# A change to a kernel

A Trainium2 kernel in raw Bass. Each change is traced through the code before it is run; then its result is given, and at the end why.

## The inputs

From the reference program:

~~~python
kernel_name = 'mk_macaron_d2_jaxref_r4_62ea2a'
~~~

The reference program's inputs, by name, type and shape:

~~~text
L0_attn_x: float32 [2, 2048, 256]
L0_attn_Wq: float32 [256, 256]
L0_attn_Wk: float32 [256, 256]
L0_attn_Wv: float32 [256, 256]
L0_attn_Wo: float32 [256, 256]
L0_ffn_gate_w: float32 [2, 256]
L0_ffn_w1: float32 [2, 256, 1024]
L0_ffn_b1: float32 [2, 1024]
L0_ffn_w2: float32 [2, 1024, 256]
L0_ffn_b2: float32 [2, 256]
L0_ffn_sw1: float32 [256, 1024]
L0_ffn_sb1: float32 [1024]
L0_ffn_sw2: float32 [1024, 256]
L0_ffn_sb2: float32 [256]
L1_attn_W_qkv: float32 [256, 256]
L1_attn_W_o: float32 [256, 256]
L1_ffn_w_gate: float32 [704, 256]
L1_ffn_w_up: float32 [704, 256]
L1_ffn_w_down: float32 [256, 704]
~~~

## The kernel

This version passes the check below. Parts that the changes do not touch are left out, as marked.

~~~python
import itertools
from contextlib import ExitStack
import concourse.bass as bass
from concourse import mybir
F32 = mybir.dt.float32
F32R = mybir.dt.float32r
BF16 = mybir.dt.bfloat16
I32 = mybir.dt.int32
U32 = mybir.dt.uint32
ALU = mybir.AluOpType
ACT = mybir.ActivationFunctionType
AX = mybir.AxisListType
P = 128
# ... lines 14 to 27 left out
        self.up = (sem, by)
# ... lines 29 to 40 left out
def build_program(nc, A):
    x_in = A["L0_attn_x"]
    nb, L, D = x_in.shape
    T = nb * L // P
    TB = L // P
    KD = D // P
# ... lines 47 to 52 left out
    NH = 16
    DH = D // NH
    GT = 4
    G = T // GT
    GW = GT * P
    HPP = P // DH
    V1 = DH + 1
    VW = 32
    assert D == KD * P and KD == 2 and DH == 16 and L % GW == 0 and NE == 3 and C0 == 8
    with ExitStack() as ctx:
# ... lines 63 to 73 left out
        psum = ctx.enter_context(nc.psum_tensor("psum", [P, 8, 512], F32))
# ... lines 75 to 88 left out
        sc = Chain(ctx.enter_context(nc.semaphore("scalar_own")))
# ... lines 90 to 97 left out
        def normalise(e, t, out):
            return e.tensor_scalar(out, x[:, t, :], mv[:, t, 0:1], rstd[:, t:t + 1], ALU.subtract, ALU.mult)
# ... lines 100 to 210 left out
        def ffn0(tag):
            with ExitStack() as scope:
# ... lines 213 to 239 left out
                XT = ring_of_pairs(scope, f"xT{tag}", [P, KD, GW], 2)
# ... lines 241 to 248 left out
                before = sb(f"before_{tag}", [P, P], BF16, scope)
# ... lines 250 to 276 left out
                xn_ok, xturn, xhi, xlo = (event(n) for n in ("xn", "f0_xturn", "xhi", "f0_xlo"))
# ... lines 278 to 334 left out
                with nc.Block() as block:
# ... lines 336 to 381 left out
                    def _(e):
                        def transposes(p, i):
# ... lines 384 to 386 left out
                            if g is not None:
                                e.wait_ge(*xn_ok(g * GT + 2 * i + 2))
# ... lines 389 to 491 left out
                    def _(e):
                        def evacuate(p, i):
# ... lines 494 to 497 left out
                            e.activation(XT[p % 2][0][:, :, 2 * i * P:2 * (i + 1) * P],
                                         psum[:, 3, :].rearrange("p (k n) -> p k n", k=KD),
                                         ACT.Copy).then_inc(*xhi.up)
# ... lines 501 to 521 left out
                        def split_high(item, dst):
                            e.wait_ge(*raw_there(item))
                            e.activation(dst, raw(item)[:], ACT.Copy).then_inc(*split_hi.up)
                        def stage(k):
                            t = SF * GT + k
                            e.wait_ge(*nmr_ok(t // GT + 1 if tag == "a" else 1))
                            if k == 0:
                                e.wait_ge(*piece_ok(0, 4))
                                e.wait_ge(*piece_ok(0, 5))
                            if k >= GT:
                                e.wait_ge(*stage_out[k % GT](k // GT))
                            e.activation(YO[1][:, k % GT, :], x[:, t, :], ACT.Identity, bias=nmr[:, t:t + 1],
                                         scale=rstd[:, t:t + 1]).then_inc(*staged.up)
                        def normal(g, i):
# ... lines 536 to 541 left out
                            for j in range(2 * i, 2 * i + 2):
                                t = g * GT + j
                                e.activation(XG[p % 2][:, j, :], x[:, t, :], ACT.Identity, bias=nmr[:, t:t + 1],
                                             scale=rstd[:, t:t + 1]).then_inc(*xn_ok.up)
                        e.wait_ge(*turned(1))
                        e.activation(b1[:].rearrange("p e c -> p (e c)"), psum[:, 0, 0:NE * C0], ACT.Copy).then_inc(
# ... lines 548 to 584 left out
                    def _(e):
# ... lines 586 to 627 left out
                        def routes():
# ... lines 629 to 633 left out
                            e.tensor_scalar(q, cut[:, 3:4], float(GW), float(-GW), ALU.mult, ALU.add).then_inc(*dv.up())
                            small(e.tensor_scalar(more, cut[:, 3:4], float(-GW), float(T * P + GW), ALU.mult, ALU.add))
                            e.tensor_scalar(mixed_i[:], row_of, q, None, ALU.add).then_inc(*dv.up())
                            small(e.tensor_scalar(back[:], pos[:], high, more, ALU.is_lt, ALU.mult))
                            small(e.tensor_tensor(back[:], back[:], second[:], ALU.mult))
                            e.tensor_tensor(back_i[:], back[:], pos[:], ALU.add).then_inc(*route_ok.up)
# ... lines 640 to 645 left out
                        def split_low(item, dst, nth):
                            hi, lo = dst
                            e.wait_ge(*split_hi(nth))
# ... lines 649 to 654 left out
                        def others():
# ... lines 656 to 658 left out
                            e.tensor_tensor(other[:, 1, :], psum[:, 3, 0:D], other[:, 1, :], ALU.add).then_inc(*other_ok.up)
                        def finish(p, chosen):
# ... lines 661 to 666 left out
                            for j in range(GT // 2):
                                ps = psum[:, 4 + p % 2 * 2 + j, :]
                                if g is None:
                                    ex = 1 if r == G else chosen[r]
                                    e.tensor_tensor(YO[r % 2][:, 2 * j:2 * j + 2, :], ps.rearrange("p (t d) -> p t d", d=D),
                                                    other[:, ex, :].unsqueeze(1).to_broadcast([P, 2, D]),
                                                    ALU.add).then_inc(*done.up)
                                else:
                                    t = g * GT + 2 * j
                                    pair = x[:, t:t + 2, :].rearrange("p t d -> p (t d)")
                                    e.scalar_tensor_tensor(out=pair, in0=ps, scalar=0.5, in1=pair, op0=ALU.mult,
                                                           op1=ALU.add).then_inc(*done.up)
# ... lines 679 to 682 left out
                        def second_bias(i):
# ... lines 684 to 688 left out
                            else:
                                e.wait_ge(*b2_ok(i))
                                e.tensor_tensor(other[:], both, other[:], ALU.add).then_inc(*b2_ok.up)
                        def add_back(k):
# ... lines 693 to 696 left out
                            e.scalar_tensor_tensor(out=x[:, t, :], in0=YO[k // GT % 2][:, k % GT, :], scalar=0.5,
                                                   in1=x[:, t, :], op0=ALU.mult, op1=ALU.add).then_inc(*added.up)
# ... lines 699 to 767 left out
                    def _(e):
# ... lines 769 to 781 left out
                        def scatter(k):
                            e.wait_ge(*pos_ok(k + 1))
                            for g in groups_of(k):
                                e.wait_ge(*xn_ok(g * GT + GT))
# ... lines 786 to 813 left out
                        e.memset(before[:], 1.0).then_inc(*pl.up())
# ... lines 815 to 860 left out
                xn_ok.close(T)
# ... lines 862 to 897 left out
        def attn0():
            with ExitStack() as scope:
# ... lines 900 to 905 left out
                XN, XT = ring(scope, "axn", [P, D], 2), ring_of_pairs(scope, "axT", [P, D], 2)
                MN, QK = sb("amn", [P, 2, 2 * D], scope=scope), ring(scope, "aqk", [P, 2 * D], 4)
                V, QT = ring(scope, "av", [P, NH * V1 + VW - V1], 4), ring(scope, "aqT", [P, 2 * KD, P], 3)
                QE, AT = ring(scope, "aqe", [P, KD, 2, P], 2), ring(scope, "aat", [P, NH, P], 2)
                ST, DN = ring(scope, "ast", [P, KD, HPP, VW], 2), ring(scope, "adn", [P, 2, NH], 2)
# ... lines 911 to 914 left out
                gu = sb("gu_raw", [P, 2, C1, D], scope=scope)
                guq = ring(scope, "gu_q", [P, D], 2)
                dn = sb("dn_raw", [P, KD, H1], scope=scope)
# ... lines 918 to 923 stand in the diff
                w_turn, w_hi, w_lo, wq_sum, wq_ok = (event(f"a0_{n}") for n in ("w_turn", "w_hi", "w_lo", "wq_sum", "wq"))
                pool_ok, ones_ok = event("a0_masks"), event("a0_ones")
                xn_ok, xhi, proj, min_ok, exp_ok = (event(n) for n in ("xn", "xhi", "a0_proj", "a0_min", "a0_exp"))
                v_ok, qk_ok, qkturn, qt_ok, qe_ok = (event(f"a0_{n}") for n in ("v", "qk", "qkturn", "qt", "qe"))
                sc_ok, st_ok, kv_ok, po_ok = (event(f"a0_{n}") for n in ("sc", "st", "kv", "po"))
                at_vec, at_act, at_pool, pmask_ok = (event(f"a0_{n}") for n in ("at_vec", "at_act", "at_pool", "pmask"))
                os_ok, oturn, ao_ok, aohi, out_ok = (event(f"a0_{n}") for n in ("os", "oturn", "ao", "aohi", "out"))
                u_ok, misc_in, misc_free = event("a0_u"), event("a0_misc_in"), event("a0_misc_free")
# ... lines 932 to 953 left out
                misc_use = {}
                for n in range(T + 8):
                    if 0 <= n - 1 < T:
                        misc_use["x", n - 1] = len(misc_use)
                    for second in (False, True):
                        if second and 0 <= n - 7 < T:
                            misc_use["o", n - 7] = len(misc_use)
                        i = weights_at(n, second)
                        if i is not None and turned_at(i):
                            misc_use["w", i] = len(misc_use)
                def four(at, q):
                    return at.rearrange("p (k r i) n -> p k r i n", k=KD, r=NH // 4)[:, :, q]
                def stage(n, lag):
                    return 0 <= n - lag < T
                with nc.Block() as block:
# ... lines 969 to 984 left out
                    def _(e):
# ... lines 986 to 991 left out
                        def spare(key):
                            if misc_use[key]:
                                e.wait_ge(*misc_free(misc_use[key]))
# ... lines 995 to 1000 left out
                        def weights(n, second):
                            i = weights_at(n, second)
                            if i is None or not turned_at(i):
                                return
                            kind, a, c = turned_at(i)
                            rows = P if c < C1 - 1 else R1
                            if kind == "plain":
                                spare(("w", i))
                                e.wait_ge(*w_in[a](3))
                                turn_raw(misc, WRAW[a]).then_inc(*misc_in.up)
                            if kind == "chunk":
                                j = a * C1 + c
                                e.wait_ge(*wq_ok(j + 1))
                                spare(("w", i))
                                for k in range(KD):
                                    m = e.transpose(misc[:, k * P:k * P + rows],
                                                    guq[j % 2][0:rows, k * P:(k + 1) * P], ident[0:rows, 0:rows])
                                m.then_inc(*misc_in.up)
                            if kind == "down":
                                e.wait_ge(*wq_ok(2 * C1 + a + 1))
                                spare(("w", i))
                                e.transpose(misc[0:rows, 0:P], dnq[:, c * P:c * P + rows],
                                            ident[:]).then_inc(*misc_in.up)
                        def divide_turn(t):
                            e.wait_ge(*os_ok(t + 1))
                            e.wait_ge(*qt_ok(min(t + 3, T)))
                            if t + 2 >= T:
                                e.wait_ge(*ao_ok(t))
                            for q in range(NH // 4):
                                m = e.transpose(pqt[:, q * P:(q + 1) * P], OS[t % 2][:, q * P:(q + 1) * P], ident[:])
                            m.then_inc(*oturn.up)
                        def x_turn(t):
                            e.wait_ge(*xn_ok(t + 1))
                            spare(("x", t))
                            for k in range(KD):
                                m = e.transpose(misc[:, k * P:(k + 1) * P], XN[t % 2][:, k * P:(k + 1) * P], ident[:])
                            m.then_inc(*misc_in.up)
                        def output(t):
                            e.wait_ge(*misc_free(misc_use["o", t] + 1))
                            e.wait_ge(*v_ok(min(t + 6, T)))
                            if t + 5 >= T:
                                e.wait_ge(*u_ok(t))
                            split_product(pv[:, 0:D], AOT[t % 2], [w[:] for w in wo0T]).then_inc(*out_ok.up)
# ... lines 1044 to 1057 stand in the diff
                                r0 = h % 4 * VW
                                m = e.matmul(po[r0:r0 + VW, h // 4 * P:(h // 4 + 1) * P], v[:, h * V1:h * V1 + VW],
                                             at[:, h, :], start=False, stop=(h // 4 == NH // 4 - 1),
                                             skip_group_check=True, tile_position=(0, r0))
                            m.then_inc(*po_ok.up)
                        def running_sum(t):
                            for k in range(KD):
                                m = e.matmul(kv[:, k, :], QK[t % 4][:, D + k * P:D + (k + 1) * P],
                                             V[t % 4][:, k * HPP * V1:(k + 1) * HPP * V1],
                                             start=(t % TB == 0 and k == 0), stop=(t % TB == TB - 1),
                                             skip_group_check=True)
                            m.then_inc(*kv_ok.up)
                        def qk_turn(t):
                            e.wait_ge(*qk_ok(t + 1))
                            if t >= 3:
                                e.wait_ge(*ao_ok(t - 2))
# ... lines 1074 to 1102 stand in the diff
                            elif t:
                                e.wait_ge(*v_ok(t))
                            split_product(pv[:, 0:D], xt, [w[:, :, 2 * D:3 * D] for w in wqkv0T]).then_inc(*proj.up)
                        e.wait_ge(*ident_ok(1))
                        for i in range(4):
# ... lines 1108 to 1110 left out
                            turn_raw(pat[i % 2], WRAW[i % 2]).then_inc(*w_turn.up)
                        for n in range(T + 8):
                            if stage(n, 6):
                                divide_turn(n - 6)
                            if stage(n, 1):
# ... lines 1116 to 1121 stand in the diff
                            if stage(n, 5):
                                running_sum(n - 5)
                            if stage(n, 3):
                                qk_turn(n - 3)
                            if stage(n, 7):
                                t = n - 7
                                e.wait_ge(*ao_ok(t + 1))
                                spare(("o", t))
                                for k in range(KD):
# ... lines 1131 to 1143 stand in the diff
                            e.wait_ge(*misc_in(misc_use[key] + 1))
                        def weights(n, second):
                            i = weights_at(n, second)
                            if i is None or not turned_at(i):
                                return
                            kind, a, c = turned_at(i)
                            rows = P if c < C1 - 1 else R1
                            psk = misc.rearrange("p (k n) -> p k n", k=KD)
                            if kind == "plain":
                                turned(("w", i))
                                e.activation((wqkv1T, wo1T)[a][:], psk, ACT.Copy).then_inc(*misc_free.up)
                            if kind == "chunk":
                                turned(("w", i))
                                e.activation((wgT, wuT)[a][:, :, c * P:c * P + rows],
                                             misc[:, 0:KD * P].rearrange("p (k n) -> p k n", k=KD)[:, :, 0:rows],
                                             ACT.Copy).then_inc(*misc_free.up)
                            if kind == "down":
# ... lines 1161 to 1173 stand in the diff
                        for i in range(4):
                            out = wqkv0T[0][:, :, i * D:(i + 1) * D] if i < 3 else wo0T[0][:]
                            e.wait_ge(*w_turn(i + 1))
                            e.activation(out, pat[i % 2].rearrange("p (k n) -> p k n", k=KD),
                                         ACT.Copy).then_inc(*w_hi.up)
                        e.wait_ge(*ones_ok(1))
                        for n in range(T + 8):
                            if stage(n, 1):
                                t = n - 1
                                turned(("x", t))
# ... lines 1184 to 1189 stand in the diff
                                if t >= 2:
                                    e.wait_ge(*oturn(t - 1))
                                e.activation(OS[t % 2][:], po, ACT.Copy).then_inc(*os_ok.up)
                            weights(n, False)
                            if stage(n, 3):
# ... lines 1195 to 1198 left out
                                e.activation(QT[t % 3][:], pqt.rearrange("p (j n) -> p j n", n=P),
                                             ACT.Copy).then_inc(*qt_ok.up)
                            if stage(n, 7):
                                t = n - 7
                                turned(("o", t))
# ... lines 1204 to 1223 stand in the diff
                        def weights(n, second):
                            i = weights_at(n, second)
                            if i is None or not quantised_at(i):
                                return
                            a, c = quantised_at(i)
                            rows = P if c < C1 - 1 or a == 2 else R1
                            if a < 2:
                                e.wait_ge(*gu_in[a](2))
                                if a or c:
                                    e.wait_ge(*wq_ok(a * C1 + c))
                                q = Quantise(gu[0:rows, a, c, :], D, rows, qtmp, guq[c % 2][0:rows], wq_sum, wq_ok)
                            else:
                                e.wait_ge(*dn_in(1))
                                e.wait_ge(*wq_ok(CH + c))
                                q = Quantise(dn[:, c, :], H1, P, qtmp, dnq[:], wq_sum, wq_ok)
                            for step in range(7):
                                q.vector(e, step)
                        def divide(t):
                            pov, dnm = pqt.rearrange("p (h e) -> p h e", h=NH), DN[t % 2]
                            e.wait_ge(*oturn(t + 1))
                            e.tensor_scalar(dnm[:, 0, :], pov[:, :, DH], CLIP, None, ALU.max).then_inc(*dv.up())
                            e.wait_ge(*dv.now())
                            e.reciprocal(dnm[:, 1, :], dnm[:, 0, :]).then_inc(*dv.up())
                            e.wait_ge(*dv.now())
                            if t >= 2:
                                e.wait_ge(*misc_in(misc_use["o", t - 2] + 1))
                            e.tensor_tensor(AO[t % 2][:].rearrange("p (h e) -> p h e", h=NH), pov[:, :, 0:DH],
                                            dnm[:, 1, :].unsqueeze(2).to_broadcast([P, NH, DH]),
                                            ALU.mult).then_inc(*ao_ok.up)
                        def before(t):
                            st = ST[t % 2]
                            if t >= 2:
                                e.wait_ge(*po_ok(t - 1))
                            if t % TB == 0:
                                if t:
                                    e.wait_ge(*kv_ok(t))
                                e.memset(st[:], 0.0).then_inc(*st_ok.up)
                                return
                            e.wait_ge(*kv_ok(t))
# ... lines 1263 to 1274 stand in the diff
                            e.memset(v[:, NH * V1:], 0.0)
                            e.memset(v[:, 0:NH * V1].rearrange("p (h e) -> p h e", e=V1)[:, :, DH:V1], 1.0)
                        for st in ST:
# ... lines 1278 to 1281 left out
                        for i in range(4):
                            hi, lo = ([w[:, :, i * D:(i + 1) * D] for w in wqkv0T] if i < 3 else [w[:] for w in wo0T])
                            e.wait_ge(*w_hi(i + 1))
                            e.tensor_tensor(lo, pat[i % 2].rearrange("p (k n) -> p k n", k=KD), hi.bitcast(F32),
                                            ALU.subtract).then_inc(*w_lo.up)
                        e.wait_ge(*pool_ok(1))
                        e.tensor_reduce(pmask[:], hmask[:].rearrange("p (a i) n -> p i n a", i=2), AX.X,
                                        ALU.max).then_inc(*pmask_ok.up)
# ... lines 1290 to 1314 stand in the diff
                                e.wait_ge(*aohi(t + 1))
                                e.tensor_tensor(lo[:], misc[:, 0:D], hi[:].bitcast(F32),
# ... lines 1317 to 1340 stand in the diff
                            i = weights_at(n, second)
                            if i is None or not quantised_at(i - 1):
                                return
                            a, c = quantised_at(i - 1)
                            rows = P if c < C1 - 1 or a == 2 else R1
                            if a < 2:
                                j = a * C1 + c
                                e.wait_ge(*wq_sum(j + 1))
                                if j >= 2:
                                    e.wait_ge(*misc_in(misc_use["w", 7 + 2 * (j - 2)] + 1))
                                Quantise(gu[0:rows, a, c, :], D, rows, qtmp, guq[c % 2][0:rows], wq_sum, wq_ok).gpsimd(e)
                            else:
                                e.wait_ge(*wq_sum(CH + c + 1))
# ... lines 1354 to 1362 stand in the diff
                        e.wait_ge(*pl.now())
                        e.affine_select(out=causal[:], in_=one[:, 0:P], compare_op=ALU.is_ge, fill=0.0, base=0,
                                        pattern=[[1, P]], channel_multiplier=-1)
                        e.affine_select(out=hmask[:], in_=one[:].rearrange("p (h n) -> p h n", h=HPP),
                                        compare_op=ALU.is_ge, fill=0.0, base=0, pattern=[[-DH, HPP], [0, P]],
                                        channel_multiplier=1).then_inc(*pl.up())
                        e.wait_ge(*pl.now())
                        e.affine_select(out=hmask[:], in_=hmask[:], compare_op=ALU.is_ge, fill=0.0, base=DH - 1,
                                        pattern=[[DH, HPP], [0, P]], channel_multiplier=-1).then_inc(*pool_ok.up)
                        e.wait_ge(*pool_ok(1))
                        e.wait_ge(*pmask_ok(1))
                        for n in range(T + 8):
                            weights(n, False)
                            if stage(n, 3):
# ... lines 1377 to 1391 stand in the diff
                std_ok.close(1)
        def ffn1(tag, store):
            with ExitStack() as scope:
                W1 = C1 * P
                XN, XQ = ring(scope, f"fxn{tag}", [P, D], 2), ring(scope, f"fxq{tag}", [P, D], 4)
                XT, SG = ring_of_pairs(scope, f"fxT{tag}", [P, D], 2), ring(scope, f"fsg{tag}", [P, H1], 2)
# ... lines 1398 to 1407 left out
                pg, pu, px, ph, po = psum[:, 0:2, :], psum[:, 2:4, :], psum[:, 4, :], psum[:, 5:7, :], psum[:, 7, :]
# ... lines 1409 to 1413 left out
                xn_ok, xsum, xq_ok, xturn, xhi = (event(f"f1_{n}") for n in ("xn", "xsum", "xq", "xturn", "xhi"))
# ... lines 1415 to 1422 left out
                def quantise_x(t):
                    return QuantiseMax(XN[t % 2][:], D, P, TMX[t % 2], XQ[t % 4][:], xsum, xq_ok).events(t, xy, xabs)
# ... lines 1425 to 1430 left out
                with nc.Block() as block:
                    @block.tensor
                    def _(e):
# ... lines 1434 to 1472 left out
                        def down_high(t):
                            if t:
                                e.wait_ge(*u_ok(t))
                            for c in range(C1):
                                for i in range(2):
                                    e.matmul(po[:, 0:D], HT[t % 2][0][:, c * P:(c + 1) * P], wd[i][:, c, :],
                                             start=(c == i == 0), stop=False)
                        def down_low(t):
                            e.wait_ge(*hlo(t + 1))
                            for c in range(C1):
                                d = e.matmul(po[:, 0:D], HT[t % 2][1][:, c * P:(c + 1) * P], wd[0][:, c, :], start=False,
# ... lines 1484 to 1518 left out
                    def _(e):
                        def normal(t):
                            if t >= 2:
                                e.wait_ge(*xsum(t - 1))
                            e.activation(XN[t % 2][:], x[:, t, :], ACT.Identity, bias=offset[:, t:t + 1],
                                         scale=rstd[:, t:t + 1]).then_inc(*xn_ok.up)
                        def high_x(t):
# ... lines 1526 to 1528 left out
                            e.activation(XT[t % 2][0][:], px[:, 0:D], ACT.Copy).then_inc(*xhi.up)
                        def low_x(t):
                            e.wait_ge(*xleft(t + 1))
                            e.activation(XT[t % 2][1][:], px[:, 0:D], ACT.Copy).then_inc(*xlo.up)
                        e.wait_ge(*stats_ok(0))
                        std_of(e, 0, T).then_inc(*std_ok.up)
                        e.activation(wg[0][:], wgT[:], ACT.Copy).then_inc(*whi_ok.up)
# ... lines 1536 to 1541 left out
                        e.activation(wu[0][:], wuT[:], ACT.Copy).then_inc(*whi_ok.up)
                        normal(3)
                        quantise_x(2).scalar(e)
                        e.activation(wd[0][:], wdT[:], ACT.Copy).then_inc(*whi_ok.up)
                        high_x(0)
                        low_x(0)
                        for t in range(T + LAG):
# ... lines 1549 to 1554 left out
                            if t >= LAG:
# ... lines 1556 to 1558 left out
                                e.activation(HT[m % 2][0][:], phf[:, 0:W1], ACT.Copy).then_inc(*hhi.up)
# ... lines 1560 to 1565 left out
                            if t >= LAG:
                                e.wait_ge(*hleft(m + 1))
                                e.activation(HT[m % 2][1][:], phf[:, 0:W1], ACT.Copy).then_inc(*hlo.up)
# ... lines 1569 to 1573 left out
                    def _(e):
                        def residual(t):
                            e.wait_ge(*down_ok(t + 1))
                            e.scalar_tensor_tensor(out=x[:, t, :], in0=po[:, 0:D], scalar=0.5, in1=x[:, t, :],
                                                   op0=ALU.mult, op1=ALU.add).then_inc(*u_ok.up)
# ... lines 1579 to 1581 left out
                        def step_x(t, i):
                            if i == 0:
                                e.wait_ge(*xn_ok(t + 1))
# ... lines 1585 to 1664 left out
        def attn1():
            with ExitStack() as scope:
                NPT = 3
                KR = NPT * DH
                KM = KR + 2
                HALF = 64
# ... lines 1671 to 1685 left out
                XN, XT = ring(scope, "sxn", [P, D], 2), sb("sxT", [P, KD, GW], scope=scope)
# ... lines 1687 to 1699 left out
                po = psum[:, 7, :]
# ... lines 1701 to 1704 left out
                xn_ok, part0 = event("a1_xn"), event("a1_part0")
                mx_ok, fill_ok, ones_in = event("a1_mx"), event("a1_fill"), event("a1_ones_in", 16)
                st_ok, exp_ok, pv_ok, ot_ok = (event(f"a1_{n}") for n in ("st", "exp", "pv", "ot"))
# ... lines 1708 to 1780 left out
                with nc.Block() as block:
                    @block.sync
                    def _(e):
# ... lines 1784 to 1789 left out
                        for what in plan():
# ... lines 1791 to 1797 left out
                            if kind == "stack":
# ... lines 1799 to 1806 left out
                                for dst, which in ((KS[n % 2], KEY), (QS[n % 2], QRY)):
                                    for j, part in enumerate(which):
                                        src = parts[part, g * HG * DH:(g + 1) * HG * DH, b * L:(b + 1) * L].rearrange(
                                            "(r i f) n -> i f r n", i=2, f=DH)[:, :, :, cols]
                                        for i in range(2):
                                            row = HALF * i + j * DH
                                            e.dma_start(dst[row:row + DH, :, cols].bitcast(F32), src[i]).then_inc(*stack_in[n % 2].up)
# ... lines 1814 to 1826 left out
                    def _(e):
# ... lines 1828 to 1831 left out
                        for what in plan():
                            kind, *at = what
                            if kind == "turn":
                                b, t = at
                                n, ps = b * TB + t, bank(what)
                                e.wait_ge(*xn_ok(n + 1))
# ... lines 1838 to 1856 left out
                            if kind == "max":
# ... lines 1858 to 1860 left out
                                rows = slice(HALF * a, HALF * a + KR)
# ... lines 1862 to 1864 left out
                                e.matmul(bank(what), QS[n % 2][rows, pr, q0:q0 + P],
                                         KS[n % 2][rows, pr, jc * GW:(jc + 1) * GW], start=True, stop=True,
                                         tile_position=(HALF * a, 0)).then_inc(*pm_in.up)
# ... lines 1868 to 1872 left out
                            if kind == "score":
# ... lines 1874 to 1876 left out
                                rows = slice(HALF * a, HALF * a + KM)
# ... lines 1878 to 1881 left out
                                if s >= 3:
                                    e.wait_ge(*exp_ok(s - 2))
                                e.matmul(st[s % 3], KS[n % 2][rows, pr, jt * P:(jt + 1) * P],
                                         QS[n % 2][rows, pr, ic * GW:(ic + 1) * GW], start=True, stop=True,
                                         tile_position=(HALF * a, 0)).then_inc(*st_ok.up)
                            if kind == "pv":
                                j, half = at
# ... lines 1889 to 1895 left out
                                e.wait_ge(*exp_ok((j + 1) * HG))
                                for hq in range(HG):
                                    c0 = (g * HG + hq) * V1
                                    m = e.matmul(po[32 * hq:32 * hq + VW, cols], VB[b][:, jt, c0:c0 + VW],
                                                 PR[j % 2][:, hq, cols], start=(jt == half == 0), stop=(jt == TB - 1),
                                                 tile_position=(0, 32 * hq), skip_group_check=True)
# ... lines 1902 to 1926 left out
                    def _(e):
# ... lines 1928 to 1930 left out
                        for what in plan():
                            kind, *at = what
                            if kind == "turn":
# ... lines 1934 to 1938 left out
                                e.activation(XT[:, :, t % GT * P:(t % GT + 1) * P],
                                             bank(what)[:, 0:D].rearrange("p (k n) -> p k n", k=KD),
                                             ACT.Copy).then_inc(*pm_free[use[what] % 4].up)
                            if kind == "parts":
# ... lines 1943 to 1946 left out
                                e.activation(PART[o][:, 0, :], bank(what), ACT.Copy).then_inc(*part0.up)
                            if kind == "value":
                                b, t = at
                                e.wait_ge(*made(what))
                                e.activation(
                                    VB[b][:, t, 0:NH * V1].rearrange("p (h e) -> p h e", e=V1)[:, :, 0:DH],
                                    bank(what)[:, 0:D].rearrange("p (h e) -> p h e", h=NH),
                                    ACT.Copy).then_inc(*pm_free[use[what] % 4].up)
                            if kind == "score":
# ... lines 1956 to 1960 left out
                                e.activation(PR[j % 2][:, HEAD[i], :], st[s % 3], ACT.Exp,
                                             scale=float(DH) ** -0.5).then_inc(*exp_ok.up)
                            if kind == "end":
# ... lines 1964 to 1967 left out
                                e.activation(OT[:], po, ACT.Copy).then_inc(*ot_ok.up)
                            if kind == "ao":
# ... lines 1970 to 1975 left out
                                e.activation(AOT[t % 2][:], bank(what)[:, 0:D], ACT.Copy).then_inc(
# ... lines 1977 to 2077 left out
~~~

## The check

Each version is built for the chip and then run in the instruction-level simulator with its race detector on. The run must end, and the outputs must be finite and agree with the reference within bounds. A version can fail by a data race, a semaphore race, a deadlock, NaN or inf, wrong values, a read of memory that it has not written, or a refusal by the build. The simulator fills memory that was never written with NaN and refuses most reads of bytes that still belong to an earlier tile.

## Change 1, to the kernel above

~~~diff
--- before.py
+++ after.py
@@ -918,6 +918,7 @@
                 dnq = sb("dn_q", [P, H1], scope=scope)
                 misc, pqk, pv, pqt = (psum[:, b, :] for b in range(4))
                 pat, po = (psum[:, 4, :], psum[:, 5, :]), psum[:, 6, :]
+                quads = (pat[0], pat[1], po, pqk)
                 kv = psum[:, 7, 0:KD * HPP * V1].rearrange("p (k e) -> p k e", k=KD)
                 w_in = [event(f"a0_w_in{i}", 16) for i in range(2)]
                 gu_in, dn_in = [event(f"a0_gu_in{m}", 16) for m in range(2)], event("a0_dn_in", 16)
@@ -1044,14 +1045,12 @@
                         def heads_product(t):
                             qt, st, at, v = QT[t % 3], ST[t % 2], AT[t % 2], V[t % 4]
                             e.wait_ge(*st_ok(t + 1))
-                            if t:
-                                e.wait_ge(*os_ok(t))
+                            e.wait_ge(*at_vec(2 * t + 2))
                             for q in range(NH // 4):
                                 k, h0 = q * 4 // HPP, q * 4 % HPP
                                 e.matmul(po[:, q * P:(q + 1) * P],
                                          st[:, k, h0:h0 + 4, :].rearrange("p h e -> p (h e)"), qt[:, k, :],
                                          start=(q == 0), stop=False, skip_group_check=True)
-                            e.wait_ge(*at_vec(2 * t + 2))
                             e.wait_ge(*at_pool(2 * t + 2))
                             e.wait_ge(*v_ok(t + 1))
                             for h in range(NH):
@@ -1074,29 +1073,31 @@
                             for j in range(2 * KD):
                                 m = e.transpose(pqt[:, j * P:(j + 1) * P], QK[t % 4][:, j * P:(j + 1) * P], ident[:])
                             m.then_inc(*qkturn.up)
-                        def scores(t, half):
-                            j = 2 * t + half
+                        def scores(t):
                             e.wait_ge(*qe_ok(t + 1))
-                            if j:
-                                e.wait_ge(*at_vec(j))
-                                e.wait_ge(*at_act(j))
+                            e.wait_ge(*qk_ok(min(t + 3, T)))
+                            if t:
+                                e.wait_ge(*at_vec(2 * t))
+                                e.wait_ge(*at_act(2 * t))
+                                e.wait_ge(*os_ok(t))
                             else:
                                 e.wait_ge(*w_lo(4))
                             for k in range(KD):
-                                for i in range(2):
-                                    rows = slice(32 * (2 * half + i), 32 * (2 * half + i + 1))
-                                    m = e.matmul(pat[i][:, 2 * k * P:2 * (k + 1) * P], QT[t % 3][rows, KD + k, :],
+                                for q in range(4):
+                                    rows = slice(32 * q, 32 * (q + 1))
+                                    m = e.matmul(quads[q][:, 2 * k * P:2 * (k + 1) * P], QT[t % 3][rows, KD + k, :],
                                                  QE[t % 2][rows, k, :, :].rearrange("p i n -> p (i n)"),
                                                  start=(k == 0), stop=(k == KD - 1), skip_group_check=True,
-                                                 tile_position=(32 * (2 * half + i), 0))
-                                    if k == KD - 1:
-                                        m.then_inc(*sc_ok.up)
+                                                 tile_position=(32 * q, 0))
+                            m.then_inc(*sc_ok.up)
                         def project(t):
                             xt = XT[t % 2]
                             e.wait_ge(*misc_free(misc_use["x", t] + 1))
                             e.wait_ge(*w_lo(4))
                             if t:
                                 e.wait_ge(*qk_ok(t))
+                            if t >= 3:
+                                e.wait_ge(*at_act(2 * (t - 3) + 1))
                             split_product(pqk, xt, [w[:, :, 0:2 * D] for w in wqkv0T]).then_inc(*proj.up)
                             if t >= 6:
                                 e.wait_ge(*u_ok(t - 5))
@@ -1116,6 +1117,8 @@
                                 x_turn(n - 1)
                             if stage(n, 8):
                                 output(n - 8)
+                            if stage(n, 2):
+                                project(n - 2)
                             if stage(n, 5):
                                 heads_product(n - 5)
                             weights(n, False)
@@ -1131,13 +1134,9 @@
                                     m = e.transpose(misc[:, k * P:(k + 1) * P], AO[t % 2][:, k * P:(k + 1) * P],
                                                     ident[:])
                                 m.then_inc(*misc_in.up)
-                            if stage(n, 4):
-                                scores(n - 4, 0)
-                            if stage(n, 2):
-                                project(n - 2)
                             weights(n, True)
                             if stage(n, 4):
-                                scores(n - 4, 1)
+                                scores(n - 4)
                     @block.scalar
                     def _(e):
                         def turned(key):
@@ -1161,13 +1160,12 @@
                                 turned(("w", i))
                                 e.activation(wdT[0:rows, c, a * P:(a + 1) * P], misc[0:rows, 0:P],
                                              ACT.Copy).then_inc(*misc_free.up)
-                        def copy_scores(t, half):
-                            j = 2 * t + half
-                            e.wait_ge(*sc_ok(2 * j + 2))
+                        def copy_scores(t, q):
+                            e.wait_ge(*sc_ok(t + 1))
                             if t >= 2:
                                 e.wait_ge(*po_ok(t - 1))
-                            e.activation(four(AT[t % 2], 2 * half + 1),
-                                         pat[1].rearrange("p (k i n) -> p k i n", k=KD, i=2),
+                            e.activation(four(AT[t % 2], q),
+                                         quads[q].rearrange("p (k i n) -> p k i n", k=KD, i=2),
                                          ACT.Copy).then_inc(*at_act.up)
                         e.wait_ge(*stats_ok(0))
                         std_of(e, 0, T).then_inc(*std_ok.up)
@@ -1184,6 +1182,16 @@
                                 if t >= 2:
                                     e.wait_ge(*proj(2 * (t - 1)))
                                 e.activation(XT[t % 2][0][:], misc[:, 0:D], ACT.Copy).then_inc(*xhi.up)
+                            if stage(n, 2):
+                                t = n - 2
+                                e.wait_ge(*min_ok(t + 1))
+                                e.activation(MN[:, 1, :], MN[:, 0, :], ACT.Exp).then_inc(*exp_ok.up)
+                                e.wait_ge(*proj(2 * t + 2))
+                                if t >= 4:
+                                    e.wait_ge(*kv_ok(t - 3))
+                                e.activation(V[t % 4][:, 0:NH * V1].rearrange("p (h e) -> p h e", e=V1)[:, :, 0:DH],
+                                             pv[:, 0:D].rearrange("p (h e) -> p h e", h=NH),
+                                             ACT.Copy).then_inc(*v_ok.up)
                             if stage(n, 5):
                                 t = n - 5
                                 e.wait_ge(*po_ok(t + 1))
@@ -1204,20 +1212,9 @@
                                 if t >= 2:
                                     e.wait_ge(*out_ok(t - 1))
                                 e.activation(AOT[t % 2][0][:], misc[:, 0:D], ACT.Copy).then_inc(*aohi.up)
-                            if stage(n, 4):
-                                copy_scores(n - 4, 0)
-                            if stage(n, 2):
-                                t = n - 2
-                                e.wait_ge(*min_ok(t + 1))
-                                e.activation(MN[:, 1, :], MN[:, 0, :], ACT.Exp).then_inc(*exp_ok.up)
-                                e.wait_ge(*proj(2 * t + 2))
-                                if t >= 4:
-                                    e.wait_ge(*kv_ok(t - 3))
-                                e.activation(V[t % 4][:, 0:NH * V1].rearrange("p (h e) -> p h e", e=V1)[:, :, 0:DH],
-                                             pv[:, 0:D].rearrange("p (h e) -> p h e", h=NH),
-                                             ACT.Copy).then_inc(*v_ok.up)
                             weights(n, True)
                             if stage(n, 4):
+                                copy_scores(n - 4, 3)
                                 copy_scores(n - 4, 1)
                     @block.vector
                     def _(e):
@@ -1263,12 +1260,11 @@
                             e.tensor_tensor(st[:, :, :, 0:V1], kv.rearrange("p k (h e) -> p k h e", h=HPP),
                                             hmask[:, :, 0:V1].unsqueeze(1).to_broadcast([P, KD, HPP, V1]),
                                             ALU.mult).then_inc(*st_ok.up)
-                        def mask_scores(t, half):
-                            j = 2 * t + half
-                            e.wait_ge(*sc_ok(2 * j + 1))
+                        def mask_scores(t, q):
+                            e.wait_ge(*sc_ok(t + 1))
                             if t >= 2:
                                 e.wait_ge(*po_ok(t - 1))
-                            e.tensor_tensor(four(AT[t % 2], 2 * half), pat[0].rearrange("p (k i n) -> p k i n", k=KD, i=2),
+                            e.tensor_tensor(four(AT[t % 2], q), quads[q].rearrange("p (k i n) -> p k i n", k=KD, i=2),
                                             causal[:].unsqueeze(1).unsqueeze(1).to_broadcast([P, KD, 2, P]),
                                             ALU.mult).then_inc(*at_vec.up)
                         for v in V:
@@ -1290,25 +1286,41 @@
                         e.wait_ge(*ones_ok(1))
                         before(0)
                         for n in range(T + 8):
+                            if stage(n, 6):
+                                divide(n - 6)
                             if stage(n, 1):
                                 t = n - 1
                                 hi, lo = XT[t % 2]
                                 e.wait_ge(*xhi(t + 1))
                                 e.tensor_tensor(lo[:], misc[:, 0:D], hi[:].bitcast(F32),
                                                 ALU.subtract).then_inc(*misc_free.up)
-                            if stage(n, 6):
-                                divide(n - 6)
-                            if stage(n, 0):
-                                if n >= 2:
-                                    e.wait_ge(*misc_in(misc_use["x", n - 2] + 1))
-                                normalise(e, n, XN[n % 2][:]).then_inc(*xn_ok.up)
-                            weights(n, False)
+                            if stage(n, 2):
+                                t = n - 2
+                                e.wait_ge(*proj(2 * t + 1))
+                                if t:
+                                    e.wait_ge(*qk_ok(t))
+                                e.tensor_scalar(MN[:, 0, :], pqk, 0.0, None, ALU.min).then_inc(*min_ok.up)
                             if stage(n, 8):
                                 t = n - 8
                                 e.wait_ge(*out_ok(t + 1))
                                 e.tensor_tensor(x[:, t, :], pv[:, 0:D], x[:, t, :], ALU.add).then_inc(*u_ok.up)
                                 e.wait_ge(*u_ok(t + 1))
                                 tile_stats(e, t)
+                            if stage(n, 2):
+                                t = n - 2
+                                e.wait_ge(*exp_ok(t + 1))
+                                if t >= 4:
+                                    e.wait_ge(*kv_ok(t - 3))
+                                e.scalar_tensor_tensor(out=QK[t % 4][:], in0=pqk, scalar=0.0, in1=MN[:, 1, :],
+                                                       op0=ALU.max, op1=ALU.add).then_inc(*qk_ok.up)
+                            if stage(n, 0):
+                                if n >= 2:
+                                    e.wait_ge(*misc_in(misc_use["x", n - 2] + 1))
+                                normalise(e, n, XN[n % 2][:]).then_inc(*xn_ok.up)
+                            weights(n, False)
+                            weights(n, True)
+                            if stage(n, 4) and n > 4:
+                                before(n - 4)
                             if stage(n, 7):
                                 t = n - 7
                                 hi, lo = AOT[t % 2]
@@ -1317,24 +1329,7 @@
                                                 ALU.subtract).then_inc(*misc_free.up)
                             if stage(n, 4):
                                 mask_scores(n - 4, 0)
-                                if n > 4:
-                                    before(n - 4)
-                            if stage(n, 2):
-                                t = n - 2
-                                e.wait_ge(*proj(2 * t + 1))
-                                if t:
-                                    e.wait_ge(*qk_ok(t))
-                                e.tensor_scalar(MN[:, 0, :], pqk, 0.0, None, ALU.min).then_inc(*min_ok.up)
-                            weights(n, True)
-                            if stage(n, 4):
-                                mask_scores(n - 4, 1)
-                            if stage(n, 2):
-                                t = n - 2
-                                e.wait_ge(*exp_ok(t + 1))
-                                if t >= 4:
-                                    e.wait_ge(*kv_ok(t - 3))
-                                e.scalar_tensor_tensor(out=QK[t % 4][:], in0=pqk, scalar=0.0, in1=MN[:, 1, :],
-                                                       op0=ALU.max, op1=ALU.add).then_inc(*qk_ok.up)
+                                mask_scores(n - 4, 2)
                     @block.gpsimd
                     def _(e):
                         def weights(n, second):
@@ -1354,9 +1349,9 @@
                                 if c:
                                     e.wait_ge(*misc_in(misc_use["w", 5 + 2 * CH + C1] + 1))
                                 Quantise(dn[:, c, :], H1, P, qtmp, dnq[:], wq_sum, wq_ok).gpsimd(e)
-                        def mask_odd(t, half):
-                            part = four(AT[t % 2], 2 * half + 1)
-                            e.wait_ge(*at_act(2 * t + half + 1))
+                        def mask_odd(t, nth, q):
+                            part = four(AT[t % 2], q)
+                            e.wait_ge(*at_act(2 * t + nth + 1))
                             e.tensor_tensor(part, part, causal[:].unsqueeze(1).unsqueeze(1).to_broadcast([P, KD, 2, P]),
                                             ALU.mult).then_inc(*at_pool.up)
                         e.memset(one[:], 1.0).then_inc(*pl.up())
@@ -1377,15 +1372,14 @@
                                 t = n - 3
                                 e.wait_ge(*qt_ok(t + 1))
                                 if t >= 2:
-                                    e.wait_ge(*sc_ok(4 * (t - 1)))
+                                    e.wait_ge(*sc_ok(t - 1))
                                 e.tensor_tensor(QE[t % 2][:], QT[t % 3][:, 0:KD, :].unsqueeze(2).to_broadcast([P, KD, 2, P]),
                                                 pmask[:].unsqueeze(1).to_broadcast([P, KD, 2, P]),
                                                 ALU.mult).then_inc(*qe_ok.up)
                             if stage(n, 4):
-                                mask_odd(n - 4, 0)
+                                mask_odd(n - 4, 0, 3)
+                                mask_odd(n - 4, 1, 1)
                             weights(n, True)
-                            if stage(n, 4):
-                                mask_odd(n - 4, 1)
                 for ev in (xn_ok, xhi, min_ok, exp_ok, v_ok, qk_ok, qkturn, qt_ok, st_ok, kv_ok, po_ok, os_ok, oturn,
                            ao_ok, aohi, out_ok, u_ok, stats_ok):
                     ev.close(T)
~~~

### Trace

1. Diff by hunk.
- `quads = (pat[0], pat[1], po, pqk)` names banks 4, 5, 6, 1.
- `heads_product`: `os_ok(t)` removed, `at_vec(2t+2)` moved ahead of the first write to `po`.
- `scores(t)`: one call per tile, four banks, one `sc_ok` increment; new waits `qk_ok(min(t+3,T))`, `at_act(2t)`, `os_ok(t)`.
- `project`: new wait `at_act(2(t-3)+1)`.
- PE loop: `project(n-2)` moves before `heads_product(n-5)`; `scores(n-4)` goes last.
- Scalar: `copy_scores(t, q)` for q=3 then 1, at the end; exp and V copy move up.
- Vector: `divide`, the low half of x, min, add, qk, normalise, both `weights`, `before`, AOT low, masks q=0 and 2.
- Pool: `mask_odd` for q=3 and 1, before `weights(n, True)`; QE waits `sc_ok(t - 1)`.

2. Head mapping. `four` splits 16 heads as k=2, r=4, i=2 and picks r=q. Quadrant q uses rows 32q..32q+31 of QT and writes columns 2kP..2(k+1)P, so 256 floats for each k, 512 in all: one bank. The old code put quadrant 2*half+i in `pat[i]` and copied to `four(..., 2*half+i)`. The new one stores bank `quads[q]` to `four(..., q)`. The heads agree.

3. Matmul legality. Each bank is written by one row tile only: `tile_position=(32 * q, 0)`, q up to 3, the same positions as before. The Trainium skill warns about different row tiles in one bank; here the four tiles have four banks. `start=(k == 0)` clears a bank's bits once, k=1 lands on other columns. `m.then_inc(*sc_ok.up)` sits on q=3, k=1, the last of eight. The TensorE page states that matmuls start and complete in program order and that a single increment on the last is sound. So `sc_ok(t+1)` covers all four banks.

4. Bank 1 (`pqk`). Does scores(t) overwrite a projection still in use? At n=t+4 PE has issued project(t+2), and `qk_ok(t+3)` is the vector's last read of it. Near the end min gives T; no later projection exists. Does project overwrite scores? project(t) at n=t+2 follows scores(t-3) from n=t+1. Scalar copies q=3 first, so count 2(t-3)+1 is exactly the copy out of `pqk`. At t=2 (n=4) project precedes scores(0), so no wait is needed. In the tail, scores(t) after scores(t-1) waits `at_act(2t)`. Closed.

5. Bank 6 (`po`). scores(t) waits `os_ok(t)`: tile t-1 was copied out by scalar, and heads_product(t-1) stands earlier in the same n. heads_product(t) at n=t+5 then writes with `start=(q == 0)` after `at_vec(2t+2)`, both vector masks done, one being q=2 from `po`. The removed `os_ok(t)` was already waited by PE in scores(t); for t=0 there is no earlier copy. The first matmul spans 4*32=128 partitions, so its start clears all quadrants that scores set. OS reads only after `po_ok`.

6. Banks 4 and 5. Tile 0 waits `w_lo(4)`, the last vector read of `pat`, which itself follows `w_hi(4)`. Later tiles wait `at_vec(2t)` and `at_act(2t)`. These are full counts of two per tile on each engine.

7. AT, QE. AT[t%2] is written after `po_ok(t-1)`, that is heads_product(t-2). `mask_odd(t, 0, 3)` waits 2t+1 and takes q=3, `mask_odd(t, 1, 1)` waits 2t+2 and takes q=1: the scalar order. QE at tile t waits `sc_ok(t-1)`, scores(t-2), the previous user of that slot; the factor 4 vanished with one increment per tile. A hidden QT wait (lines 1195-1198) is not printed.

8. MN, QK, V. Scalar's exp for tile t waits `min_ok(t+1)`, and vector's min waited `qk_ok(t)`, so MN[1] is free; MN[0] is free since qk of t-1 waited exp. V and QK keep `kv_ok(t-3)`, which is running_sum(t-4) and follows heads_product(t-4) on PE. `pv`: output(n-8) waits `v_ok(n-2)`, then project waits `u_ok(n-7)`.

9. Can the trip stall at project? Middle trip n=10: PE runs divide_turn(4), x_turn(9), output(2), then the `pqk` half of project(8), incrementing `proj` to 17, then stops at `u_ok(3)`. Vector runs divide(4), x low(9), min(8) on `proj(17)`, then the add for tile 2, giving `u_ok(3)`. PE fills `pv`; scalar has done exp after `min_ok(9)` and takes V on `proj(18)`. Vector qk(8) needs `exp_ok(9)`, and `kv_ok(5)` from n=9. No cycle.

10. Rest of the trip n=10. heads_product(5) needs `st_ok(6)`, `at_vec(12)`, `at_pool(12)`: all from n=9. running_sum(5) gives `kv_ok(6)` before vector's before(6). qk_turn(7) needs `qk_ok(8)` from n=9 and `ao_ok(5)` from divide(4), first in vector's trip. The AO turn of tile 3 needs the misc bank freed by scalar `weights(n, False)`, which follows scalar's OS copy on `po_ok(6)`. Scores(6) needs `qe_ok(7)` from Pool at n=9, `qk_ok(9)` from this trip, `os_ok(6)` from this trip. Scalar and vector finish on `sc_ok(7)`.

11. Weights against the new order. Vector `weights(n, True)` now precedes AOT low, while PE's `weights(n, True)` needs that low half to free misc, and Pool's second weights follows masks that need scores. Could vector wait for Pool of the same half step? Vector item j waits `wq_ok(j)`; Pool does an item one index later (`quantised_at(i - 1)`). Chunk j is turned at index 7+2j by `misc_use["w", 7 + 2 * (j - 2)]`, so chunks are two indices apart. Pool's item j-1 therefore belongs to index i-1, which is either the first half of the same n, ahead of all masks, or the previous n. Vector does not hang on chunks.

12. Could PE `weights(n, True)` wait for a `wq_ok` that Pool gives only in its own `weights(n, True)`, now behind `mask_odd` and so behind scores? That would be a cycle if a turn shares an index with Pool's item. `weights_at`, `turned_at` and `quantised_at` stand in lines 932 to 953, not printed, so this cannot be shown. The pipeline of quantise, then Pool one index later, then turn suggests a turn after Pool. No printed line puts them on one index.

13. Tail, n from T+2 on: project is absent; scores up to n=T+3 use clamped `qk_ok(T)`; divide_turn has `ao_ok(t)` when t+2>=T; output has `u_ok(t)` when t+5>=T. First trips n=0..3: vector only normalises, x low, min and qk; `before(0)` ran ahead of the loop. Closed counts of T for the listed events are unchanged; `sc_ok` is not in that list.

14. Weighing. The riskiest new access is the scores write into `pqk`, closed by `qk_ok(min(t + 3, T))` on one side and `at_act(2 * (t - 3) + 1)` on the other; `po` is closed by `os_ok(t)` and the moved `at_vec`. The remaining doubt is a hang from Pool's later second weights half, resting on unprinted lines. The forecast is a pass.

Verdict before the run: it passes the check (chance of passing: 83 in 100).

### Result

The version failed with a data race.

~~~text
PsumBankConflict: PSUM bank conflict (core 0): PE WRITE(psum) and the earlier Activation READ(psum) both use PSUM bank 3, partitions 0-31, and nothing orders them: the earlier instruction is Activation instruction #394 and engine PE is only synchronized with Activation instructions through #393.
Prior Instruction I-9824 : ACT Activation wait:S[a0_qkturn]>=1 out=[dt.float32@aqT0_set:[[512, 128], [1, 512]]] in=[dt.float32@psum_set+1536:[[4096, 128], [1, 512]], 0, 1, 0] func=ActivationFunctionType.Copy  update:S[a0_qt]++1
Current Instruction I-7082 :  PE Matmult wait:S[a0_qk]>=2 out=[dt.float32@psum_set+1536:[[4096, 128], [1, 128]]] in=[dt.float32@ident_set:[[128, 128], [1, 128]], dt.float32@aqk1_set:[[512, 128], [1, 128]]] start_tensor_calc=True stop_tensor_calc=True is_transpose=True tile_size=(128, 128) tile_position=(0, 0) 
~~~

## Trying a fix

PE's transpose, waiting for `a0_qk` 2, is `qk_turn(1)` at n=4. It writes `pqt`, bank 3, while Activation #394, waiting for `a0_qkturn` 1, may still read tile 0 there for `QT`. Before the change, scalar copied `QT` of tile 0 at n=3 ahead of exp of tile 1; `exp_ok(2)`, then `qk_ok(2)`, carried that order to PE. The hunk that moves exp and the V copy to the head of scalar's trip reverses it. PE's wait `v_ok(2)` in `project(2)` reaches the V copy, likely #393, one short. From t=3 `divide_turn(t - 3)` supplies `qt_ok(t)`; t=1 and t=2 lack it. A repair must order each transpose after the previous `QT` copy. A wait in `qk_turn` does so and keeps the new scalar order. The other printed users of `pqt` have their waits.

~~~diff
--- before.py
+++ after.py
@@ -1069,4 +1069,6 @@
                         def qk_turn(t):
                             e.wait_ge(*qk_ok(t + 1))
+                            if t:
+                                e.wait_ge(*qt_ok(t))
                             if t >= 3:
                                 e.wait_ge(*ao_ok(t - 2))
~~~

`qt_ok(t)` counts the copies of tiles 0 to t-1, so bank 3 is free before `qk_turn(t)`. The copy belongs to scalar's previous trip and needs only earlier PE work, so no cycle arises. The next `a0_qt` increment follows this turn through `qkturn`, so the count cannot race. What remains is a second fault hidden by this one: another order that ran through exp, or a stall of the weight halves in unprinted lines. A pass is likely. Chance of passing: 83 in 100.

The patched version passed the check.

The pass confirms that ordering `qk_turn` after the earlier `QT` copy cures the fault; the patched version was not run on a chip. Only t=1 needed the wait; from t=2 it repeats an order already held, so it gives up no part of the change. The cause says "t=1 and t=2 lack it", but at n=5 `heads_product(0)` has waited `at_pool(2)`, which covers tile 1's copy. That #393 is the V copy was a guess.

## Why change 1 failed

The rule comes from the Trainium skill's page on PSUM: two engines that touch one bank and quadrant need an ordering, here a wait on the reader's completion. Before the change no wait on PE's way to `qk_turn(1)` named that read. It was covered because the scalar queue is strict FIFO and exp of the next tile stood behind the `QT` copy. `ao_ok` in `qk_turn` starts at t=3.

On a chip an overlap would raise `PSUM_COLLISION` and corrupt QT of tile 0; whether timing makes them overlap is not run.

The trace in hindsight. No step visited `pqt`, bank 3. Step 8 followed the moved exp through MN, QK and V and asked only whether its own buffers were free. It did not ask which scalar instruction the exp had jumped over and who relied on `exp_ok` to cover it. Step 10 listed "qk_turn(7) needs `qk_ok(8)` from n=9 and `ao_ok(5)`" as a progress check, without asking whether these order the previous bank-3 read. At that middle trip `divide_turn(4)` supplies `qt_ok(7)`, which hides the gap. Step 13 ran the first trips only as "n=0..3"; n=4, one trip further, has neither `divide_turn` nor `heads_product`. Step 14 therefore named the wrong remaining doubt: it weighed `pqk`, `po` and a hang, and left bank 3 out. Step 1 lists `at_act(2t)` as a new wait, though the old `scores(t, 0)` already had it as `at_act(j)`; nothing rests on that.

The hang left open in step 12 did not appear: the patched version keeps the same order of Pool's masks and weights and ran through in the simulator.

To carry over. When a block moves ahead of another on the same engine, check every wait that also covered the instruction it jumped over, on its own semaphore or on a later one that passes its order on, as `qk_ok` does for `exp_ok` here, and run the start-up trips until every stage of the pipeline is live.
